# Attention stage: PSUM ring of three banks moved from the first-pass scores to the score/exp path, first pass given two double-bank buffers, semaphore counts redone

A Trainium2 kernel in raw Bass, reviewed for correctness before it was run.

## The reference

~~~python
import numpy as np
import jax
import jax.numpy as jnp
def _softmax(x, axis=-1):
    return jax.nn.softmax(x, axis=axis)
def _gelu(x):
    return jax.nn.gelu(x, approximate=True)
def _silu(x):
    return jax.nn.silu(x)
def _sigmoid(x):
    return jax.nn.sigmoid(x)
def _layernorm(x, axis=-1, eps=1e-05):
    m = jnp.mean(x, axis=axis, keepdims=True)
    v = jnp.var(x, axis=axis, keepdims=True)
    return (x - m) / jnp.sqrt(v + eps)
def _scatter_add(tgt, idx, src, axis=0):
    return tgt.at[idx].add(src)
def _segment_sum(src, seg, n):
    return jax.ops.segment_sum(src, seg, n)
kernel_name = 'mk_seq_postln_d1_jaxref_r4_68da40'
def setup_inputs(seed: int=0):
    np.random.seed(seed)
    _w = jnp.asarray
    def _L0_attn_setup():
        import jax, jax.numpy as jnp
        from jax import lax
        import numpy as np
        import math
        EMBED_DIM = 256
        NUM_HEADS = 16
        REDUCTION = 2
        key = jax.random.key(seed)
        ks = jax.random.split(key, 11)
        B, N, C = (2, 1024, EMBED_DIM)
        s = 1.0 / math.sqrt(C)
        return {'x': jax.random.normal(ks[0], (B, N, C), jnp.float32), 'q_w': jax.random.normal(ks[1], (C, C), jnp.float32) * s, 'q_b': jax.random.normal(ks[2], (C,), jnp.float32) * s, 'k_w': jax.random.normal(ks[3], (C, C), jnp.float32) * s, 'k_b': jax.random.normal(ks[4], (C,), jnp.float32) * s, 'v_w': jax.random.normal(ks[5], (C, C), jnp.float32) * s, 'v_b': jax.random.normal(ks[6], (C,), jnp.float32) * s, 'conv_w': jax.random.normal(ks[7], (C, 1, 3), jnp.float32) * 0.5, 'conv_b': jax.random.normal(ks[8], (C,), jnp.float32) * 0.1, 'out_w': jax.random.normal(ks[9], (C, C), jnp.float32) * s, 'out_b': jax.random.normal(ks[10], (C,), jnp.float32) * s}
    _L0_attn_in = _L0_attn_setup()
    def _L0_ffn_setup():
        import jax, jax.numpy as jnp
        import numpy as np
        B, S, H, F, G = (8, 512, 256, 1024, 128)
        EPS = 1e-05
        def _dequant(q, scales, g):
            K, N = q.shape
            w = (q.astype(jnp.float32) - 128.0).reshape(K // g, g, N) * scales[:, None, :]
            return w.reshape(K, N)
        key = jax.random.key(seed)
        ks = jax.random.split(key, 8)
        x = jax.random.normal(ks[0], (B, S, H), dtype=jnp.float32)
        ln_gamma = jnp.ones((H,), jnp.float32)
        ln_beta = jnp.zeros((H,), jnp.float32)
        fc1_q = jax.random.randint(ks[1], (H, F), 0, 64, dtype=jnp.int32)
        fc2_q = jax.random.randint(ks[2], (F, H), 0, 64, dtype=jnp.int32)
        fc1_scales = jax.random.uniform(ks[3], (H // G, F), jnp.float32) * 0.02 + 0.001
        fc2_scales = jax.random.uniform(ks[4], (F // G, H), jnp.float32) * 0.02 + 0.001
        fc1_bias = jax.random.normal(ks[5], (F,), jnp.float32) * 0.02
        fc2_bias = jax.random.normal(ks[6], (H,), jnp.float32) * 0.02
        return {'x': x, 'ln_gamma': ln_gamma, 'ln_beta': ln_beta, 'fc1_q': fc1_q, 'fc1_scales': fc1_scales, 'fc1_bias': fc1_bias, 'fc2_q': fc2_q, 'fc2_scales': fc2_scales, 'fc2_bias': fc2_bias}
    _L0_ffn_in = _L0_ffn_setup()
    _d = {'L0_attn_x': _L0_attn_in['x'], 'L0_attn_q_w': _L0_attn_in['q_w'], 'L0_attn_q_b': _L0_attn_in['q_b'], 'L0_attn_k_w': _L0_attn_in['k_w'], 'L0_attn_k_b': _L0_attn_in['k_b'], 'L0_attn_v_w': _L0_attn_in['v_w'], 'L0_attn_v_b': _L0_attn_in['v_b'], 'L0_attn_conv_w': _L0_attn_in['conv_w'], 'L0_attn_conv_b': _L0_attn_in['conv_b'], 'L0_attn_out_w': _L0_attn_in['out_w'], 'L0_attn_out_b': _L0_attn_in['out_b'], 'L0_ffn_ln_gamma': _L0_ffn_in['ln_gamma'], 'L0_ffn_ln_beta': _L0_ffn_in['ln_beta'], 'L0_ffn_fc1_q': _L0_ffn_in['fc1_q'], 'L0_ffn_fc1_scales': _L0_ffn_in['fc1_scales'], 'L0_ffn_fc1_bias': _L0_ffn_in['fc1_bias'], 'L0_ffn_fc2_q': _L0_ffn_in['fc2_q'], 'L0_ffn_fc2_scales': _L0_ffn_in['fc2_scales'], 'L0_ffn_fc2_bias': _L0_ffn_in['fc2_bias']}
    _x0 = _d['L0_attn_x']
    _d['L0_attn_x'] = jax.random.normal(jax.random.fold_in(jax.random.key(seed), 1), (8, 2048, 256), dtype=_x0.dtype)
    del _x0
    return _d
def reference(L0_attn_x, L0_attn_q_w, L0_attn_q_b, L0_attn_k_w, L0_attn_k_b, L0_attn_v_w, L0_attn_v_b, L0_attn_conv_w, L0_attn_conv_b, L0_attn_out_w, L0_attn_out_b, L0_ffn_ln_gamma, L0_ffn_ln_beta, L0_ffn_fc1_q, L0_ffn_fc1_scales, L0_ffn_fc1_bias, L0_ffn_fc2_q, L0_ffn_fc2_scales, L0_ffn_fc2_bias):
    def _L0_attn_ref(x, q_w, q_b, k_w, k_b, v_w, v_b, conv_w, conv_b, out_w, out_b):
        import jax, jax.numpy as jnp
        from jax import lax
        import numpy as np
        import math
        EMBED_DIM = 256
        NUM_HEADS = 16
        REDUCTION = 2
        B, N, C = x.shape
        H = NUM_HEADS
        D = C // H
        scale = 1.0 / math.sqrt(D)
        q = x @ q_w.T + q_b
        xd = jnp.transpose(x, (0, 2, 1))
        xd = lax.conv_general_dilated(xd, conv_w, window_strides=(REDUCTION,), padding=[(1, 1)], feature_group_count=C, dimension_numbers=('NCH', 'OIH', 'NCH'))
        xd = xd + conv_b[None, :, None]
        xd = jnp.transpose(xd, (0, 2, 1))
        k = xd @ k_w.T + k_b
        v = xd @ v_w.T + v_b
        Nk = k.shape[1]
        q = q.reshape(B, N, H, D).transpose(0, 2, 1, 3)
        k = k.reshape(B, Nk, H, D).transpose(0, 2, 1, 3)
        v = v.reshape(B, Nk, H, D).transpose(0, 2, 1, 3)
        att = jnp.einsum('bhnd,bhmd->bhnm', q, k) * scale
        att = jax.nn.softmax(att, axis=-1)
        out = jnp.einsum('bhnm,bhmd->bhnd', att, v)
        out = out.transpose(0, 2, 1, 3).reshape(B, N, C)
        return out @ out_w.T + out_b
    def _L0_ffn_ref(x, ln_gamma, ln_beta, fc1_q, fc1_scales, fc1_bias, fc2_q, fc2_scales, fc2_bias):
        import jax, jax.numpy as jnp
        import numpy as np
        B, S, H, F, G = (8, 512, 256, 1024, 128)
        EPS = 1e-05
        def _dequant(q, scales, g):
            K, N = q.shape
            w = (q.astype(jnp.float32) - 128.0).reshape(K // g, g, N) * scales[:, None, :]
            return w.reshape(K, N)
        residual = x
        mu = jnp.mean(x, axis=-1, keepdims=True)
        var = jnp.mean(jnp.square(x - mu), axis=-1, keepdims=True)
        h = (x - mu) * jax.lax.rsqrt(var + EPS) * ln_gamma + ln_beta
        hf = h.reshape(-1, H)
        w1 = _dequant(fc1_q, fc1_scales, G)
        y = hf @ w1 + fc1_bias
        y = jax.nn.silu(y)
        w2 = _dequant(fc2_q, fc2_scales, G)
        z = y @ w2 + fc2_bias
        return residual + 0.5 * z.reshape(residual.shape)
    x = L0_attn_x
    x = _layernorm(x + _L0_attn_ref(x, L0_attn_q_w, L0_attn_q_b, L0_attn_k_w, L0_attn_k_b, L0_attn_v_w, L0_attn_v_b, L0_attn_conv_w, L0_attn_conv_b, L0_attn_out_w, L0_attn_out_b), axis=-1)
    x = _layernorm(x + _L0_ffn_ref(x, L0_ffn_ln_gamma, L0_ffn_ln_beta, L0_ffn_fc1_q, L0_ffn_fc1_scales, L0_ffn_fc1_bias, L0_ffn_fc2_q, L0_ffn_fc2_scales, L0_ffn_fc2_bias), axis=-1)
    return x
_drawn_inputs = setup_inputs
def setup_inputs(seed=0):
    import zlib
    import numpy as np
    out = dict(_drawn_inputs(seed))
    spreads = {'L0_ffn_ln_gamma': (1.0, 0.2), 'L0_ffn_ln_beta': (0.0, 0.1)}
    factors = {'L0_attn_q_b': 26.569,
     'L0_attn_k_b': 200.0,
     'L0_attn_v_b': 3.293,
     'L0_attn_conv_b': 2.745,
     'L0_attn_out_b': 2.714,
     'L0_ffn_fc1_bias': 63.989,
     'L0_ffn_fc2_bias': 200.0}
    for name, (base, spread) in spreads.items():
        noise = np.random.default_rng([zlib.crc32(name.encode()), seed]).standard_normal(out[name].shape)
        drawn = base * np.exp(spread * noise) if base else spread * noise
        out[name] = jnp.asarray(drawn.astype(out[name].dtype))
    for name, factor in factors.items():
        out[name] = (out[name] * factor).astype(out[name].dtype)
    return out
~~~

## The kernel before

This version passed the check below.

Parts that the change does not touch are left out, as marked.

~~~python
from contextlib import ExitStack
import concourse.bass as bass
from concourse import mybir
F32 = mybir.dt.float32
F32R = mybir.dt.float32r
I32 = mybir.dt.int32
ALU = mybir.AluOpType
ACT = mybir.ActivationFunctionType
AX = mybir.AxisListType
P = 128
B, N, C = 8, 2048, 256
H, D = 16, 16
NK = N // 2
F = 1024
QB = 512
NB = B * N // QB
BPB = N // QB
CC = C // P
FC = F // P
TT = QB // P
KB = QB // 2
KT = NK // P
G = 4
HG = H // G
KROWS = 3 * D
HALF = P // 2
VC = 2 * D
DEN = NB * H // P
STEPS = G * KT
LEAD = 12
EPS = 1e-5
QB_C, KB_C, VB_C, CB_C, GA_C, BE_C, CW_C, B1_C = 0, 2, 4, 6, 8, 10, 12, 18
NCOLS = B1_C + FC
OB_R, B2_R, S1_R, S2_R = 0, C, 2 * C, 2 * C + CC * F
NROWS = S2_R + FC * C
def build_layer(nc, x, wq_t, wk_t, wv_t, wo_t, w1_q, w2_q, cols, rows, out):
    x_blk = x.rearrange("(n t p) c -> n p t c", t=TT, p=P)
    out_blk = out.rearrange("(n t p) c -> n p t c", t=TT, p=P)
    scratch = lambda name, shape: nc.dram_tensor(name, shape, F32, kind="Internal").ap()
# ... lines 40 to 46 left out
    with ExitStack() as whole:
        keep = lambda name, shape, dt=F32: whole.enter_context(nc.sbuf_tensor(name, shape, dt))
# ... lines 49 to 58 left out
        with ExitStack() as until_finish:
            room = lambda name, shape, dt=F32: until_finish.enter_context(nc.sbuf_tensor(name, shape, dt))
# ... lines 61 to 64 left out
            q_loaded = [until_finish.enter_context(nc.semaphore(f"q_loaded{g}")) for g in range(G)]
            kv_loaded = [until_finish.enter_context(nc.semaphore(f"kv_loaded{g}")) for g in range(G)]
# ... lines 67 to 70 left out
def stage(nc):
    ctx = ExitStack()
    sb = lambda name, shape, dt=F32: ctx.enter_context(nc.sbuf_tensor(name, shape, dt))
    ps = lambda name, shape: ctx.enter_context(nc.psum_tensor(name, shape, F32))
    sem = lambda name: ctx.enter_context(nc.semaphore(name))
    return ctx, sb, ps, sem
def load_q(sp, e, n, g):
    for h in range(2):
        for r, src in enumerate((e["q_hi_d"], e["q_hi_d"], e["q_lo_d"])):
            heads = src[n][g * HG * D:(g + 1) * HG * D, :].rearrange("(a h d) t -> h d a t", h=2, d=D)
            at = h * HALF + r * D
            sp.dma_start(e["q_s"][g][at:at + D, :, :].bitcast(F32), heads[h]).then_inc(e["q_loaded"][g], 16)
def load_kv(sp, e, b, g):
    for h in range(2):
        for r, src in enumerate((e["k_hi_d"], e["k_lo_d"], e["k_hi_d"])):
            heads = src[b][g * HG * D:(g + 1) * HG * D, :].rearrange("(a h d) t -> h d a t", h=2, d=D)
            at = h * HALF + r * D
            sp.dma_start(e["k_s"][g][at:at + D, :, :].bitcast(F32), heads[h]).then_inc(e["kv_loaded"][g], 16)
    vs = e["v_d"][b].rearrange("(t p) c -> p t c", p=P)[:, :, g * HG * VC:(g + 1) * HG * VC]
    sp.dma_start(e["v_s"][g][:, :, :, :].rearrange("p t h c -> p t (h c)"), vs).then_inc(e["kv_loaded"][g], 16)
def setup(nc, e):
# ... lines 92 to 94 left out
    with ctx:
# ... lines 96 to 108 left out
        FH = FC // 2
# ... lines 110 to 131 left out
        def _(pool):
            pool.memset(ones[:, :], 1.0).then_inc(consts, 1)
            pool.memset(half[:, :], 0.5).then_inc(consts, 1)
            pool.memset(minus_half[:, :], -0.5).then_inc(consts, 1)
            pool.memset(ident[:, :], 0.0).then_inc(masked, 1)
            pool.wait_ge(masked, 1)
            pool.affine_select(out=ident[:, :], in_=ident[:, :], compare_op=ALU.not_equal, fill=1.0, base=0,
# ... lines 139 to 148 left out
        @block.scalar
        def _(act):
            act.wait_ge(w2_loaded, 3 * 16)
            for k in (0, FH):
                nc.scalar.activation(w2_s[:, k:k + FH, :], w2_s[:, k:k + FH, :], ACT.Copy, scale=0.25)\
                    .then_inc(scaled, 1)
        @block.tensor
        def _(pe):
            pe.wait_ge(consts, 3)
            pe.wait_ge(small_loaded, 2 * 16)
            pe.matmul(b2_ps[:, :], half[:, :], row[:, B2_R:B2_R + C], start=True, stop=True).then_inc(bias_up, 1)
            pe.wait_ge(w1_up, CC)
            for f in range(FC):
                for c in range(CC):
                    last = pe.matmul(b1_ps[:, f:f + 1], w1_f[:, c, f * P:(f + 1) * P], col[:, BE_C + c:BE_C + c + 1],
                                     start=c == 0, stop=c == CC - 1)
            last.then_inc(b1_done, 1)
            pe.wait_ge(vb_up, CC)
            pe.wait_ge(wo_loaded, 16)
            for c in range(CC):
                pe.matmul(ob_ps[:, :], vb_wide[:, c, :], wo[:, c, :], start=c == 0, stop=False)
            pe.matmul(ob_ps[:, :], ones[0:1, :], row[:, OB_R:OB_R + C], start=False, stop=True).then_inc(bias_up, 1)
        @block.vector
        def _(dve):
# ... lines 173 to 203 left out
def project(nc, e):
    x_blk, col, ident, wq, wk, wv, qb_scaled = (
        e[k] for k in ("x_blk", "col", "ident", "wq", "wk", "wv", "qb_scaled"))
    q_hi_d, q_lo_d, k_hi_d, k_lo_d, v_d = (e[k] for k in ("q_hi_d", "q_lo_d", "k_hi_d", "k_lo_d", "v_d"))
    ctx, sb, ps, sem = stage(nc)
    with ctx:
        two = range(2)
# ... lines 211 to 220 left out
        v_f = [sb(f"v_f{i}", [P, KB // P, H, VC]) for i in two]
        xt_ps = [ps(f"xt_ps{c}", [P, QB]) for c in range(CC)]
        q_ps = [ps(f"q_ps{c}", [P, QB]) for c in range(CC)]
        k_ps, v_ps = ps("k_ps", [P, CC, KB]), ps("v_ps", [P, KB // P, C])
        x_loaded = [sem(f"x_loaded{j}") for j in range(BPB)]
        stored = [sem(f"stored{i}") for i in two]
        turned, xt_up, edge_up, acc_up, conv_up = (sem(n) for n in ("turned", "xt_up", "edge_up", "acc_up", "conv_up"))
        q_mm, k_mm, v_mm = sem("q_mm"), sem("k_mm"), sem("v_mm")
        q_up, k_up, v_up = sem("q_up"), sem("k_up"), sem("v_up")
        hi_up, lo_up, ones_up = sem("hi_up"), sem("lo_up"), sem("ones_up")
        begun = sem("sp_begun1")
        ST = 5 * 16
# ... lines 233 to 243 left out
        def _(sp):
            def load(b, j):
                sp.dma_start(x_in[j][:, :, :], x_blk[BPB * b + j]).then_inc(x_loaded[j], 16)
            def store(b, j):
# ... lines 248 to 254 left out
                sp.dma_start(by_row(q_lo_d[m]), q_lo[i][:, :, :].bitcast(F32)).then_inc(stored[i], 16)
                keys = slice(j * KB, (j + 1) * KB)
                sp.dma_start(by_row(k_hi_d[b])[:, :, keys], k_hi[i][:, :, :].bitcast(F32)).then_inc(stored[i], 16)
                sp.dma_start(by_row(k_lo_d[b])[:, :, keys], k_lo[i][:, :, :].bitcast(F32)).then_inc(stored[i], 16)
                sp.dma_start(by_row(v_d[b][keys, :]), v_f[i][:, :, :, :].rearrange("p t h c -> p t (h c)"))\
                    .then_inc(stored[i], 16)
            sp.sem_inc(begun, 1)
            for given in (edge_up, conv_up, k_up, *stored):
                sp.sem_inc(given, 1)
            sp.sem_inc(v_mm, 2)
            sp.sem_inc(q_mm, 1 + CC)
            sp.sem_inc(lo_up, 3)
            sp.sem_inc(v_up, 3)
            for j in range(BPB):
                load(0, j)
            with sp.Fori(0, B - 1) as b:
                for j in range(BPB):
                    sp.wait_ge(turned, CC * (BPB * b + j + 1))
                    sp.wait_ge(begun, 1)
                    load(b + 1, j)
# ... lines 275 to 284 left out
        def _(pe):
            def turn(b, j):
                m, i = BPB * b + j, j % 2
                pe.wait_ge(x_loaded[j % BPB], 16 * (b + j // BPB + 1))
                for c in range(CC):
                    pe.wait_ge(xt_up, CC * m + c + 1)
                    for t in range(TT):
                        last = pe.transpose(xt_ps[c][:, t * P:(t + 1) * P], x_in[j % BPB][:, t, c * P:(c + 1) * P],
                                            ident[:, :])
                    last.then_inc(turned, 1)
            def products(b, j):
                m, i = BPB * b + j, j % 2
                pe.wait_ge(xt_up, CC * m + 2 * CC)
                for h in range(CC):
                    pe.wait_ge(q_up, CC * m + h + 1)
                    for c in range(CC):
                        last = pe.matmul(q_ps[h][:, :], wq[:, c, h * P:(h + 1) * P], x_t[i][:, c, 1:QB + 1],
                                         start=c == 0, stop=c == CC - 1)
                    last.then_inc(q_mm, 1)
                pe.wait_ge(conv_up, 1 + CC * m + CC)
                pe.wait_ge(k_up, 1 + CC * m)
                for h in range(CC):
                    for c in range(CC):
                        last = pe.matmul(k_ps[:, h, :], wk[:, c, h * P:(h + 1) * P], conv[i][:, c, :],
                                         start=c == 0, stop=c == CC - 1)
                last.then_inc(k_mm, 1)
                pe.wait_ge(v_up, 3 + 2 * m)
                for t in range(KB // P):
                    for c in range(CC):
                        last = pe.matmul(v_ps[:, t, :], conv[i][:, c, t * P:(t + 1) * P], wv[:, c, :],
                                         start=c == 0, stop=c == CC - 1)
                last.then_inc(v_mm, 1)
            turn(0, 0)
            each_block(pe, turn, products)
        @block.scalar
        def _(act):
            def turned_out(b, j):
                m, i = BPB * b + j, j % 2
                act.wait_ge(q_mm, 1 + CC * m)
                act.wait_ge(edge_up, 1 + m)
                for c in range(CC):
                    act.wait_ge(turned, CC * m + c + 1)
                    nc.scalar.activation(x_t[i][:, c, 1:QB + 1], xt_ps[c][:, :], ACT.Copy).then_inc(xt_up, 1)
            def products_out(b, j):
                m, i = BPB * b + j, j % 2
                act.wait_ge(lo_up, 1 + 2 * m)
                for h in range(CC):
                    act.wait_ge(q_mm, 1 + CC * m + h + 1 + CC)
                    nc.scalar.activation(q_f[i][:, h, :], q_ps[h][:, :], ACT.Identity,
                                         bias=qb_scaled[:, h:h + 1], scale=float(D) ** -0.5).then_inc(q_up, 1)
                act.wait_ge(k_mm, m + 1)
                for h in range(CC):
                    nc.scalar.activation(k_f[i][:, h, :], k_ps[:, h, :], ACT.Identity,
                                         bias=col[:, KB_C + h:KB_C + h + 1]).then_inc(k_up, 1)
                act.wait_ge(stored[i], 1 + BPB * ST // 2 * b + ST * (j // 2))
                act.wait_ge(v_mm, 1 + m + 2)
                nc.scalar.activation(v_f[i][:, :, :, 0:D], v_ps[:, :, :].rearrange("p t (h d) -> p t h d", h=H),
                                     ACT.Copy).then_inc(v_up, 2)
            act.sem_inc(xt_up, CC)
            act.sem_inc(q_up, CC)
            act.wait_ge(ones_up, 2)
            turned_out(0, 0)
            each_block(act, turned_out, products_out)
        @block.vector
        def _(dve):
            def convolve(b, j):
                m, i = BPB * b + j, j % 2
                dve.wait_ge(conv_up, 1 + CC * m)
                if j % BPB == 0:
                    dve.memset(x_t[i][:, :, 0:1], 0.0).then_inc(edge_up, 1)
                else:
                    dve.tensor_copy(x_t[i][:, :, 0:1], x_t[1 - i][:, :, QB:QB + 1]).then_inc(edge_up, 1)
                dve.wait_ge(edge_up, 1 + m + 1)
# ... lines 358 to 363 left out
                for c in range(CC):
                    dve.wait_ge(acc_up, 2 * CC * m + c + 1)
                    dve.scalar_tensor_tensor(out=acc[1][:, c, :], in0=x_t[i][:, c, 1:QB:2], scalar=w(c, 1),
                                             in1=acc[0][:, c, :], op0=ALU.mult, op1=ALU.add).then_inc(acc_up, 1)
                for c in range(CC):
                    dve.wait_ge(acc_up, 2 * CC * m + CC + c + 1)
                    dve.scalar_tensor_tensor(out=conv[i][:, c, :], in0=x_t[i][:, c, 2:QB + 1:2], scalar=w(c, 2),
                                             in1=acc[1][:, c, :], op0=ALU.mult, op1=ALU.add).then_inc(conv_up, 1)
            def upper_halves(b, j):
                m, i = BPB * b + j, j % 2
                dve.wait_ge(stored[i], 1 + BPB * ST // 2 * b + ST * (j // 2))
                dve.wait_ge(q_up, CC * m + 2 * CC)
                dve.tensor_copy(q_hi[i][:, :, :], q_f[i][:, :, :]).then_inc(hi_up, 1)
                dve.wait_ge(k_up, 1 + CC * m + CC)
                dve.tensor_copy(k_hi[i][:, :, :], k_f[i][:, :, :]).then_inc(hi_up, 1)
            convolve(0, 0)
            each_block(dve, convolve, upper_halves)
        @block.gpsimd
        def _(pool):
            for i in two:
                pool.memset(v_f[i][:, :, :, :], 1.0).then_inc(ones_up, 1)
            with pool.Fori(0, B) as b:
                for j in range(BPB):
                    m, i = BPB * b + j, j % 2
                    pool.wait_ge(stored[i], 1 + BPB * ST // 2 * b + ST * (j // 2))
                    pool.wait_ge(hi_up, 2 * m + 1)
                    pool.tensor_tensor(q_lo[i][:, :, :], q_f[i][:, :, :], q_hi[i][:, :, :].bitcast(F32),
                                       ALU.subtract).then_inc(lo_up, 1)
                    pool.wait_ge(hi_up, 2 * m + 2)
                    pool.tensor_tensor(k_lo[i][:, :, :], k_f[i][:, :, :], k_hi[i][:, :, :].bitcast(F32),
                                       ALU.subtract).then_inc(lo_up, 1)
def attention(nc, e):
    o_d, all_dens, all_rdens, ident, q_s, k_s, v_s, q_loaded, kv_loaded = (
        e[k] for k in ("o_d", "all_dens", "all_rdens", "ident", "q_s", "k_s", "v_s", "q_loaded", "kv_loaded"))
    ctx, sb, ps, sem = stage(nc)
    with ctx:
        two, groups = range(2), range(G)
        RING = 3
        probs = [sb(f"probs{i}", [P, HG, QB]) for i in two]
        half_max = [sb(f"half_max{i}", [P, TT * HG, 2]) for i in two]
        neg_max = [sb(f"neg_max{i}", [P, TT * HG]) for i in two]
        max_row = [sb(f"max_row{i}", [TT * HG, P], F32R) for i in two]
        o_sb = [sb(f"o_sb{i}", [P, QB]) for i in two]
        dens, rdens = [sb(f"dens{k}", [P, QB]) for k in range(DEN - 1)], [sb(f"rdens{k}", [P, QB]) for k in range(DEN - 1)]
        score_ps = [ps(f"score_ps{i}", [P, 2, QB]) for i in two]
        spare_ps = [ps(f"spare_ps{i}", [P, QB]) for i in range(RING)]
        pv_ps = ps("pv_ps", [P, QB])
        m_loaded = [sem(f"m_loaded{g}") for g in groups]
        o_stored = [sem(f"o_stored{i}") for i in two]
        first_mm, first_used, maxed, turned, row_up = (
            sem(n) for n in ("first_mm", "first_used", "maxed", "max_turned", "row_up"))
        scored, exped, pv_done, o_up = (sem(n) for n in ("scored", "exped", "pv_done", "o_up"))
        den_loaded, rden_up, rden_stored = sem("early_den_loaded"), sem("early_rden_up"), sem("early_rden_stored")
        begun = sem("sp_begun2")
        QL, KVL, ML, OS = 6 * 16, 7 * 16, 2 * 16, 16
        half_rows = range(2)
        TURN = (2 * KT - LEAD) % KT
        def bank(s, u):
            return spare_ps[(4 * s + u + (s - TURN - 1 + KT) // KT) % RING]
        assert (4 * STEPS + G) % RING == 0
        block = ctx.enter_context(nc.Block())
        @block.sync
        def _(sp):
            def load_max(n, g):
                sp.wait_ge(row_up, 1 + G * n + g + 1)
                sp.wait_ge(begun, 1)
                for h in half_rows:
                    at = h * HALF + KROWS
                    row = q_s[g][at:at + 1, :, :].rearrange("p a (t q) -> p (a t) q", t=TT)
                    sp.dma_start(row.bitcast(F32), max_row[g % 2][h * 2 * TT:(h + 1) * 2 * TT, :].bitcast(F32))\
                        .then_inc(m_loaded[g], 16)
            def one_block(n, refill, next_kv):
                for g in groups:
                    if g + 1 < G:
                        load_max(n, g + 1)
                    elif refill:
                        load_max(n + 1, 0)
                    if refill:
                        if next_kv is None:
                            sp.wait_ge(scored, 2 * (STEPS * n + KT * (g + 1)))
                        else:
                            sp.wait_ge(pv_done, STEPS * n + KT * (g + 1) + 2)
                            sp.wait_ge(begun, 1)
                            load_kv(sp, e, next_kv, g)
                            sp.wait_ge(kv_loaded[g], KVL * (next_kv + 1))
                        sp.wait_ge(begun, 1)
                        load_q(sp, e, n + 1, g)
                    sp.wait_ge(o_up, 1 + G * n + g + 1)
                    sp.wait_ge(begun, 1)
                    heads = o_d[n][g * HG:(g + 1) * HG, :, :].rearrange("h c t -> (h c) t")
                    sp.dma_start(heads, o_sb[g % 2][:, :]).then_inc(o_stored[g % 2], 16)
            sp.sem_inc(begun, 1)
            for given in (*o_stored, *m_loaded, o_up, row_up):
                sp.sem_inc(given, 1)
            for g in groups[1:]:
                load_kv(sp, e, 0, g)
                load_q(sp, e, 0, g)
            load_max(0, 0)
            with sp.Fori(0, B - 1) as b:
                for j in range(BPB):
                    one_block(BPB * b + j, True, b + 1 if j == BPB - 1 else None)
            for j in range(BPB - 1):
                one_block(BPB * (B - 1) + j, True, None)
            for i in two:
                sp.wait_ge(o_stored[i], 1 + OS * (DEN - 1) * P // H * G // 2)
            for k in range(DEN - 1):
                sp.dma_start(dens[k][:, :], all_dens[k]).then_inc(den_loaded, 16)
            one_block(NB - 1, False, None)
            sp.wait_ge(rden_up, DEN - 1)
            for k in range(DEN - 1):
                sp.dma_start(all_rdens[k], rdens[k][:, :]).then_inc(rden_stored, 16)
            sp.wait_ge(rden_stored, 16 * (DEN - 1))
            for i in two:
                sp.wait_ge(o_stored[i], 1 + OS * NB * G // 2)
        @block.tensor
        def _(pe):
            def first(n, part, keys):
                g, r = part // KT % G, part % KT
                n1 = n + part // STEPS
                if r == 0 and keys == 0:
                    pe.wait_ge(q_loaded[g], QL * (n1 + 1))
                    if isinstance(n1, int) and n1 == 0:
                        pe.wait_ge(kv_loaded[g], KVL)
                t, a, u = r // 2, r % 2, 2 * keys + 1
                s = part - LEAD
                behind_turn = s % KT == TURN + 1 and s > TURN - KT
                if behind_turn and keys == 1:
                    pe.wait_ge(row_up, 1 + G * n + (s - TURN - 1 + KT) // KT + 1)
                near = s % KT == TURN + 1 and keys == 0
                pe.wait_ge(first_used, 4 * (STEPS * n + part) + u + 1 + near)
                for h in half_rows:
                    at = slice(h * HALF, h * HALF + KROWS)
                    pe.matmul(bank(s, 2 * keys + h)[:, :], q_s[g][at, a, t * P:(t + 1) * P],
                              k_s[g][at, a, keys * 512:(keys + 1) * 512], start=True, stop=True)\
                        .then_inc(first_mm, 1)
            def turn_max(n, s, more):
                g = (s - TURN) // KT + 1
                pe.wait_ge(maxed, G * n + g + 1)
                pe.wait_ge(first_used, 4 * STEPS * n + (4 * (s + LEAD) + 2 if more else 4 * STEPS) + RING)
                pe.transpose(bank(s, 4)[0:TT * HG, 0:P], neg_max[g % 2][:, :], ident[:, :]).then_inc(turned, 1)
            def scores(n, s, a):
                n, s = (n + 1, 0) if s == STEPS else (n, s)
                g, t = s // KT, s % KT
                if t == 0 and a == 0:
                    pe.wait_ge(m_loaded[g], 1 + ML * (n + 1))
                pe.wait_ge(exped, 2 * (STEPS * n + s) + a + 1)
                for h in half_rows:
                    at = slice(h * HALF, h * HALF + KROWS + 1)
                    last = pe.matmul(score_ps[a][:, h, :], k_s[g][at, a, t * P:(t + 1) * P],
                                     q_s[g][at, a, :], start=True, stop=True)
                last.then_inc(scored, 1)
            def weigh(n, s):
                g, t = s // KT, s % KT
                if t == 0:
                    pe.wait_ge(o_up, 1 + G * n + g)
                pe.wait_ge(exped, 2 * (STEPS * n + s) + 4)
                for h in range(HG):
                    last = pe.matmul(pv_ps[h * VC:(h + 1) * VC, :], v_s[g][:, t, h, :], probs[s % 2][:, h, :],
                                     start=t == 0, stop=t == KT - 1)
                last.then_inc(pv_done, 1)
            def one_block(n, more):
                for s in range(STEPS):
                    ahead = more or s + LEAD < STEPS
                    follow = more or s + 1 < STEPS
                    for a in half_rows:
                        if ahead:
                            first(n, s + LEAD, a)
                        if follow:
                            scores(n, s + 1, a)
                    weigh(n, s)
                    if s % KT == TURN and (more or s + KT < STEPS):
                        turn_max(n, s, more or s + LEAD < STEPS)
            pe.sem_inc(first_used, RING)
            pe.sem_inc(exped, 2)
            for part in range(LEAD):
                for keys in half_rows:
                    first(0, part, keys)
                if part - LEAD == TURN - KT:
                    turn_max(0, part - LEAD, True)
            scores(0, 0, 0)
            scores(0, 0, 1)
            with pe.Fori(0, NB - 1) as n:
                one_block(n, True)
            one_block(NB - 1, False)
        @block.scalar
        def _(act):
            def exps(n, s):
                n, s = (n + 1, 0) if s == STEPS else (n, s)
                k = STEPS * n + s
                for a in range(2):
                    if a == 0:
                        act.wait_ge(pv_done, k + 1)
                    act.wait_ge(scored, 2 * k + a + 1)
                    nc.scalar.activation(probs[s % 2][:, 2 * a:2 * a + 2, :], score_ps[a][:, :, :], ACT.Exp)\
                        .then_inc(exped, 1)
            def one_block(n, more):
                for s in range(STEPS):
                    if more or s + 1 < STEPS:
                        exps(n, s + 1)
                    if s % KT == KT - 1:
                        g = s // KT
                        act.wait_ge(o_stored[g % 2], 1 + OS * 2 * n + OS * (g // 2))
                        act.wait_ge(pv_done, STEPS * n + s + 1 + 2)
                        nc.scalar.activation(o_sb[g % 2][:, :], pv_ps[:, :], ACT.Copy).then_inc(o_up, 1)
            act.sem_inc(pv_done, 2)
            exps(0, 0)
            with act.Fori(0, NB - 1) as n:
                one_block(n, True)
            one_block(NB - 1, False)
        @block.vector
        def _(dve):
            def maxima(n, part):
                g, r = part // KT % G, part % KT
                t, a = r // 2, r % 2
                for u in range(4):
                    h, keys = u % 2, u // 2
                    i = 4 * (STEPS * n + part) + u
                    dve.wait_ge(first_mm, i + 1)
                    c = (2 * h + a) * TT + t
                    dve.reduce_max(half_max[g % 2][:, c, keys:keys + 1], bank(part - LEAD, u)[:, :], AX.X)\
                        .then_inc(first_used, 1)
                if r == KT - 1:
                    dve.wait_ge(first_used, 4 * (STEPS * n + part + 1) + RING)
                    dve.tensor_reduce(neg_max[g % 2][:, :], half_max[g % 2][:, :, :], AX.X, ALU.max, negate=True)\
                        .then_inc(maxed, 1)
            def rows(n, s):
                g = (s - TURN) // KT + 1
                n, g = (n + 1, 0) if g == G else (n, g)
                slot, full = (g - 2, n + 1) if g >= 2 else (g + 2, n)
                dve.wait_ge(m_loaded[slot], 1 + ML * full)
                dve.wait_ge(turned, G * n + g + 1)
                dve.tensor_copy(max_row[g % 2][:, :], bank(s, 4)[0:TT * HG, 0:P]).then_inc(row_up, 1)
            def one_block(n, more):
                for s in range(STEPS):
                    if more or s + LEAD < STEPS:
                        maxima(n, s + LEAD)
                    if s % KT == TURN and (more or s + KT < STEPS):
                        rows(n, s)
            for part in range(LEAD):
                maxima(0, part)
                if part - LEAD == TURN - KT:
                    rows(0, part - LEAD)
            with dve.Fori(0, NB - 1) as n:
                one_block(n, True)
            one_block(NB - 1, False)
            dve.wait_ge(den_loaded, 16 * (DEN - 1))
            for k in range(DEN - 1):
                dve.reciprocal(rdens[k][:, :], dens[k][:, :]).then_inc(rden_up, 1)
def finish(nc, e):
    x_blk, out_blk, o_d, rden_d, all_dens, all_rdens, ident, wo = (
        e[k] for k in ("x_blk", "out_blk", "o_d", "rden_d", "all_dens", "all_rdens", "ident", "wo"))
    w1_hi, w1_lo, w2_hi, w2_lo, b1, b1_half, ob, b2_half, minus_half = (
        e[k] for k in ("w1_hi", "w1_lo", "w2_hi", "w2_lo", "b1", "b1_half", "ob", "b2_half", "minus_half"))
    ctx, sb, ps, sem = stage(nc)
    with ctx:
        two = range(2)
        RING = 4
        UNROLL = 4
        x_in = [sb(f"x_res{i}", [P, TT, C]) for i in two]
        num = [sb(f"num{i}", [P, CC, QB]) for i in two]
        rden = [sb(f"rden{i}", [P, CC, QB]) for i in two]
        r1, x1, hid, r3 = (sb(name, [P, TT, C]) for name in ("r1", "x1", "hid", "r3"))
        x1_b2 = [sb(f"x1_b2_{i}", [P, TT, C]) for i in range(UNROLL)]
        h_hi, h_lo = sb("h_hi", [P, CC, QB], F32R), sb("h_lo", [P, CC, QB], F32R)
        tanh, y = [sb(f"tanh{i}", [P, QB]) for i in two], [sb(f"y{i}", [P, QB]) for i in two]
        act_f = [sb(f"act_f{i}", [P, QB]) for i in range(RING)]
        a_hi = [sb(f"a_hi{i}", [P, FC, QB], F32R) for i in two]
        a_lo = [sb(f"a_lo{i}", [P, FC, QB], F32R) for i in two]
        y_out = [sb(f"y_out{i}", [P, TT, C]) for i in two]
        dens, rdens = sb("last_dens", [P, QB]), sb("last_rdens", [P, QB])
        stats = [sb(f"stats{i}", [P, TT, 6]) for i in range(3)]
        mv = [sb(f"mv{i}", [P, TT, 2]) for i in range(3)]
        var_e = [sb(f"var_e{i}", [P, TT]) for i in range(3)]
        rstd = [sb(f"rstd{i}", [P, TT]) for i in range(3)]
        proj_ps = [ps(f"proj_ps{i}", [P, 2, C]) for i in two]
        ht_ps = [ps(f"ht_ps{c}", [P, QB]) for c in range(CC)]
        fc1_ps = [ps(f"fc1_ps{i}", [P, QB]) for i in two]
        fc2_ps = [ps(f"fc2_ps{i}", [P, 2, C]) for i in two]
        den_loaded, rden_stored = sem("den_loaded"), sem("rden_stored")
        in_loaded = [sem(f"in_loaded{i}") for i in two]
# ... lines 644 to 652 left out
        LD = (1 + 2 * CC) * 16
        SN = 2 * TT + 1
        FIRST, LAST = -2, NB + 1
        TURNS = (NB - 4) // UNROLL
        block = ctx.enter_context(nc.Block())
        class Round:
            def __init__(self, i, k):
                self.i, self.k, self.n = i, k, UNROLL * i + 2 + k
            def has(self, d):
                return not isinstance(self.i, int) or 0 <= self.n + d < NB
            def buf(self, d, count=2):
                return (2 + self.k + d) % count
            def pair(self, d):
                return 2 * self.i + (2 + self.k + d) // 2
        def rounds(eng, body):
            for n in range(FIRST, 2):
# ... lines 669 to 675 left out
        def _(sp):
# ... lines 677 to 683 left out
            def body(r):
                n = r.n
                if r.has(0) and r.has(2):
                    sp.wait_ge(r1_up, 2 * n + 3)
                    sp.wait_ge(sp_begun, 1)
                    load(n + 2, r.buf(2))
                if r.has(-2):
                    sp.wait_ge(y_up, 1 + TT * n - TT)
                    sp.wait_ge(sp_begun, 1)
                    sp.dma_start(out_blk[n - 2], y_out[r.buf(-2)][:, :, :]).then_inc(out_stored[r.buf(-2)], 16)
            sp.sem_inc(sp_begun, 1)
            for given in (fc1_mm, ht_mm, *out_stored, hlo_up, r1_up, r3_up, x1b_up, y_up):
                sp.sem_inc(given, 1)
            sp.sem_inc(fc2_mm, 3)
            for j in two:
                load(j, j)
# ... lines 700 to 707 left out
        def _(pe):
            def project_out(n, j):
                pe.wait_ge(attn_up, n + 1)
                pe.wait_ge(r1_up, 1 + 2 * n)
                for t in range(TT):
                    for c in range(CC):
                        last = pe.matmul(proj_ps[t // 2][:, t % 2, :], num[j][:, c, t * P:(t + 1) * P], wo[:, c, :],
                                         start=c == 0, stop=c == CC - 1)
                    if t % 2:
                        last.then_inc(proj_mm, 1)
            def turn_hidden(n):
                pe.wait_ge(hid_up, TT * n + TT)
                pe.wait_ge(hlo_up, 1 + CC * n)
                for c in range(CC):
                    for t in range(TT):
                        last = pe.transpose(ht_ps[c][:, t * P:(t + 1) * P], hid[:, t, c * P:(c + 1) * P], ident[:, :])
                    last.then_inc(ht_mm, 1)
            def fc1(n, f):
                if f == 0:
# ... lines 727 to 730 left out
                for i, (w, h, c) in enumerate(pairs):
                    last = pe.matmul(fc1_ps[f % 2][:, :], w[:, c, cut], h[:, c, :], start=i == 0,
                                     stop=i == len(pairs) - 1)
                last.then_inc(fc1_mm, 1)
            def fc2(n, j, part):
                if part == 0:
                    pe.wait_ge(alo_up, FC * n + FC + RING)
                    pe.wait_ge(r3_up, 1 + 2 * n)
                t, half = part // 2, part % 2
                cut = slice(t * P, (t + 1) * P)
                for f in range(half * FC // 2, (half + 1) * FC // 2):
                    for i, (a, w) in enumerate(((a_hi, w2_hi), (a_hi, w2_lo), (a_lo, w2_hi))):
                        last = pe.matmul(fc2_ps[t // 2][:, t % 2, :], a[j][:, f, cut], w[:, f, :],
                                         start=f == 0 and i == 0, stop=f == FC - 1 and i == 2)
                if part % 4 == 3:
                    last.then_inc(fc2_mm, 1)
            def body(r):
                n = r.n
                for f in range(FC):
                    if r.has(0):
                        fc1(n, f)
                    if f == 0 and r.has(1):
                        project_out(n + 1, r.buf(1))
                    if f == FC - 1 and r.has(1):
                        turn_hidden(n + 1)
                    if r.has(-1):
                        for part in {FC - 2: (), FC - 1: (FC - 2, FC - 1)}.get(f, (f,)):
                            fc2(n - 1, r.buf(-1), part)
            rounds(pe, body)
        @block.scalar
        def _(act):
            def hidden_hi(n):
                act.wait_ge(fc1_mm, 1 + FC * n)
                for c in range(CC):
                    act.wait_ge(ht_mm, 1 + CC * n + c + 1)
                    nc.scalar.activation(h_hi[:, c, :], ht_ps[c][:, :], ACT.Copy).then_inc(hhi_up, 1)
            def body(r):
                n = r.n
                if r.has(0):
                    for f in range(FC):
                        act.wait_ge(act_up, FC * n + f + 1)
                        act.wait_ge(fc1_mm, 1 + FC * n + f + 1)
                        nc.scalar.activation(tanh[f % 2][:, :], fc1_ps[f % 2][:, :], ACT.Tanh,
                                             bias=b1_half[:, f:f + 1], scale=0.5).then_inc(pre_up, 1)
                        nc.scalar.activation(y[f % 2][:, :], fc1_ps[f % 2][:, :], ACT.Identity,
                                             bias=b1[:, f:f + 1]).then_inc(pre_up, 1)
                if r.has(1):
                    hidden_hi(n + 1)
            act.sem_inc(pre_up, 4)
            act.sem_inc(act_up, 2)
            rounds(act, body)
        @block.vector
        def _(dve):
# ... lines 784 to 814 left out
            def activate(n, j, f):
                dve.wait_ge(alo_up, FC * n + f + 1)
                dve.wait_ge(pre_up, FC * 2 * n + 2 * f + 2 + 4)
                dve.scalar_tensor_tensor(out=act_f[f % RING][:, :], in0=tanh[f % 2][:, :], scalar=1.0,
                                         in1=y[f % 2][:, :], op0=ALU.add, op1=ALU.mult).then_inc(act_up, 1)
                if f == 0:
                    dve.wait_ge(fc2_mm, 2 * n + 1)
                dve.wait_ge(act_up, FC * n + f + 3)
                dve.tensor_copy(a_hi[j][:, f, :], act_f[f % RING][:, :]).then_inc(ahi_up, 1)
            def body(r):
                n = r.n
# ... lines 826 to 898 left out
def kernel(L0_attn_x, L0_attn_q_w, L0_attn_q_b, L0_attn_k_w, L0_attn_k_b, L0_attn_v_w, L0_attn_v_b, L0_attn_conv_w,
# ... lines 900 to 921 left out
    args = {k: nc.dram_tensor(k + "_in", v.shape, mybir.dt.from_np(v.dtype), kind="ExternalInput").ap()
            for k, v in arrays.items()}
    out = nc.dram_tensor("y_out_d", (B * N, C), F32, kind="ExternalOutput").ap()
# ... lines 925 to 928 left out
~~~

## The change

The change redistributes the attention stage's PSUM. The first pass, which finds row maxima, now gets two two-bank buffers, so that one `reduce_max` covers both heads of a key half. The second-pass scores move to a ring of three single banks, and `exp` runs per head over that ring. The transposed maxima borrow one ring slot between step `TURN + 1` and step `AFTER`, and the waits on `exped`, `first_used`, `scored` and `row_up` are recounted to match.

~~~diff
--- before.py
+++ after.py
@@ -399,15 +399,15 @@
     with ctx:
         two, groups = range(2), range(G)
         RING = 3
         probs = [sb(f"probs{i}", [P, HG, QB]) for i in two]
-        half_max = [sb(f"half_max{i}", [P, TT * HG, 2]) for i in two]
+        half_max = [sb(f"half_max{i}", [P, 2, 2 * TT, 2]) for i in two]
         neg_max = [sb(f"neg_max{i}", [P, TT * HG]) for i in two]
         max_row = [sb(f"max_row{i}", [TT * HG, P], F32R) for i in two]
         o_sb = [sb(f"o_sb{i}", [P, QB]) for i in two]
         dens, rdens = [sb(f"dens{k}", [P, QB]) for k in range(DEN - 1)], [sb(f"rdens{k}", [P, QB]) for k in range(DEN - 1)]
-        score_ps = [ps(f"score_ps{i}", [P, 2, QB]) for i in two]
-        spare_ps = [ps(f"spare_ps{i}", [P, QB]) for i in range(RING)]
+        score_ps = [ps(f"score_ps{i}", [P, QB]) for i in range(RING)]
+        first_ps = [ps(f"first_ps{i}", [P, 2, NK // 2]) for i in two]
         pv_ps = ps("pv_ps", [P, QB])
         m_loaded = [sem(f"m_loaded{g}") for g in groups]
         o_stored = [sem(f"o_stored{i}") for i in two]
         first_mm, first_used, maxed, turned, row_up = (
@@ -417,10 +417,11 @@
         begun = sem("sp_begun2")
         QL, KVL, ML, OS = 6 * 16, 7 * 16, 2 * 16, 16
         half_rows = range(2)
         TURN = (2 * KT - LEAD) % KT
+        AFTER = TURN + 2
         def bank(s, u):
-            return spare_ps[(4 * s + u + (s - TURN - 1 + KT) // KT) % RING]
+            return score_ps[(4 * s + u + (s - AFTER + KT) // KT) % RING]
         assert (4 * STEPS + G) % RING == 0
         block = ctx.enter_context(nc.Block())
         @block.sync
         def _(sp):
@@ -439,9 +440,9 @@
                     elif refill:
                         load_max(n + 1, 0)
                     if refill:
                         if next_kv is None:
-                            sp.wait_ge(scored, 2 * (STEPS * n + KT * (g + 1)))
+                            sp.wait_ge(scored, 4 * (STEPS * n + KT * (g + 1)))
                         else:
                             sp.wait_ge(pv_done, STEPS * n + KT * (g + 1) + 2)
                             sp.wait_ge(begun, 1)
                             load_kv(sp, e, next_kv, g)
@@ -483,41 +484,40 @@
                 if r == 0 and keys == 0:
                     pe.wait_ge(q_loaded[g], QL * (n1 + 1))
                     if isinstance(n1, int) and n1 == 0:
                         pe.wait_ge(kv_loaded[g], KVL)
-                t, a, u = r // 2, r % 2, 2 * keys + 1
-                s = part - LEAD
-                behind_turn = s % KT == TURN + 1 and s > TURN - KT
-                if behind_turn and keys == 1:
-                    pe.wait_ge(row_up, 1 + G * n + (s - TURN - 1 + KT) // KT + 1)
-                near = s % KT == TURN + 1 and keys == 0
-                pe.wait_ge(first_used, 4 * (STEPS * n + part) + u + 1 + near)
+                t, a = r // 2, r % 2
+                pe.wait_ge(first_used, 2 * (STEPS * n + part) + keys + 1)
                 for h in half_rows:
                     at = slice(h * HALF, h * HALF + KROWS)
-                    pe.matmul(bank(s, 2 * keys + h)[:, :], q_s[g][at, a, t * P:(t + 1) * P],
-                              k_s[g][at, a, keys * 512:(keys + 1) * 512], start=True, stop=True)\
-                        .then_inc(first_mm, 1)
-            def turn_max(n, s, more):
+                    last = pe.matmul(first_ps[keys][:, h, :], q_s[g][at, a, t * P:(t + 1) * P],
+                                     k_s[g][at, a, keys * 512:(keys + 1) * 512], start=True, stop=True)
+                last.then_inc(first_mm, 1)
+            def turn_max(n, s):
                 g = (s - TURN) // KT + 1
                 pe.wait_ge(maxed, G * n + g + 1)
-                pe.wait_ge(first_used, 4 * STEPS * n + (4 * (s + LEAD) + 2 if more else 4 * STEPS) + RING)
-                pe.transpose(bank(s, 4)[0:TT * HG, 0:P], neg_max[g % 2][:, :], ident[:, :]).then_inc(turned, 1)
+                if s > 0:
+                    pe.wait_ge(exped, 4 * (STEPS * n + s + 1) + 2 + RING)
+                pe.transpose(bank(s + 1, 4)[0:TT * HG, 0:P], neg_max[g % 2][:, :], ident[:, :]).then_inc(turned, 1)
             def scores(n, s, a):
                 n, s = (n + 1, 0) if s == STEPS else (n, s)
                 g, t = s // KT, s % KT
                 if t == 0 and a == 0:
                     pe.wait_ge(m_loaded[g], 1 + ML * (n + 1))
-                pe.wait_ge(exped, 2 * (STEPS * n + s) + a + 1)
+                behind_turn = t == AFTER
+                if behind_turn and a == 1:
+                    pe.wait_ge(row_up, 1 + G * n + g + 2)
+                near = behind_turn and a == 0
+                pe.wait_ge(exped, 4 * (STEPS * n + s) + 2 * a + 2 + near)
                 for h in half_rows:
                     at = slice(h * HALF, h * HALF + KROWS + 1)
-                    last = pe.matmul(score_ps[a][:, h, :], k_s[g][at, a, t * P:(t + 1) * P],
-                                     q_s[g][at, a, :], start=True, stop=True)
-                last.then_inc(scored, 1)
+                    pe.matmul(bank(s, 2 * a + h)[:, :], k_s[g][at, a, t * P:(t + 1) * P],
+                              q_s[g][at, a, :], start=True, stop=True).then_inc(scored, 1)
             def weigh(n, s):
                 g, t = s // KT, s % KT
                 if t == 0:
                     pe.wait_ge(o_up, 1 + G * n + g)
-                pe.wait_ge(exped, 2 * (STEPS * n + s) + 4)
+                pe.wait_ge(exped, 4 * (STEPS * n + s + 1) + RING)
                 for h in range(HG):
                     last = pe.matmul(pv_ps[h * VC:(h + 1) * VC, :], v_s[g][:, t, h, :], probs[s % 2][:, h, :],
                                      start=t == 0, stop=t == KT - 1)
                 last.then_inc(pv_done, 1)
@@ -531,16 +531,16 @@
                         if follow:
                             scores(n, s + 1, a)
                     weigh(n, s)
                     if s % KT == TURN and (more or s + KT < STEPS):
-                        turn_max(n, s, more or s + LEAD < STEPS)
-            pe.sem_inc(first_used, RING)
-            pe.sem_inc(exped, 2)
+                        turn_max(n, s)
+            pe.sem_inc(first_used, 2)
+            pe.sem_inc(exped, RING)
             for part in range(LEAD):
                 for keys in half_rows:
                     first(0, part, keys)
                 if part - LEAD == TURN - KT:
-                    turn_max(0, part - LEAD, True)
+                    turn_max(0, part - LEAD)
             scores(0, 0, 0)
             scores(0, 0, 1)
             with pe.Fori(0, NB - 1) as n:
                 one_block(n, True)
@@ -549,14 +549,12 @@
         def _(act):
             def exps(n, s):
                 n, s = (n + 1, 0) if s == STEPS else (n, s)
                 k = STEPS * n + s
-                for a in range(2):
-                    if a == 0:
-                        act.wait_ge(pv_done, k + 1)
-                    act.wait_ge(scored, 2 * k + a + 1)
-                    nc.scalar.activation(probs[s % 2][:, 2 * a:2 * a + 2, :], score_ps[a][:, :, :], ACT.Exp)\
-                        .then_inc(exped, 1)
+                act.wait_ge(pv_done, k + 1)
+                for u in range(HG):
+                    act.wait_ge(scored, 4 * k + u + 1)
+                    nc.scalar.activation(probs[s % 2][:, u, :], bank(s, u)[:, :], ACT.Exp).then_inc(exped, 1)
             def one_block(n, more):
                 for s in range(STEPS):
                     if more or s + 1 < STEPS:
                         exps(n, s + 1)
@@ -574,26 +572,24 @@
         def _(dve):
             def maxima(n, part):
                 g, r = part // KT % G, part % KT
                 t, a = r // 2, r % 2
-                for u in range(4):
-                    h, keys = u % 2, u // 2
-                    i = 4 * (STEPS * n + part) + u
-                    dve.wait_ge(first_mm, i + 1)
-                    c = (2 * h + a) * TT + t
-                    dve.reduce_max(half_max[g % 2][:, c, keys:keys + 1], bank(part - LEAD, u)[:, :], AX.X)\
+                for keys in half_rows:
+                    dve.wait_ge(first_mm, 2 * (STEPS * n + part) + keys + 1)
+                    dve.reduce_max(half_max[g % 2][:, :, a * TT + t, keys], first_ps[keys][:, :, :], AX.X)\
                         .then_inc(first_used, 1)
                 if r == KT - 1:
-                    dve.wait_ge(first_used, 4 * (STEPS * n + part + 1) + RING)
-                    dve.tensor_reduce(neg_max[g % 2][:, :], half_max[g % 2][:, :, :], AX.X, ALU.max, negate=True)\
+                    dve.wait_ge(first_used, 2 * (STEPS * n + part + 1) + 2)
+                    halves = half_max[g % 2][:, :, :, :].rearrange("p h c k -> p (h c) k")
+                    dve.tensor_reduce(neg_max[g % 2][:, :], halves, AX.X, ALU.max, negate=True)\
                         .then_inc(maxed, 1)
             def rows(n, s):
                 g = (s - TURN) // KT + 1
                 n, g = (n + 1, 0) if g == G else (n, g)
                 slot, full = (g - 2, n + 1) if g >= 2 else (g + 2, n)
                 dve.wait_ge(m_loaded[slot], 1 + ML * full)
                 dve.wait_ge(turned, G * n + g + 1)
-                dve.tensor_copy(max_row[g % 2][:, :], bank(s, 4)[0:TT * HG, 0:P]).then_inc(row_up, 1)
+                dve.tensor_copy(max_row[g % 2][:, :], bank(s + 1, 4)[0:TT * HG, 0:P]).then_inc(row_up, 1)
             def one_block(n, more):
                 for s in range(STEPS):
                     if more or s + LEAD < STEPS:
                         maxima(n, s + LEAD)
~~~

## The check

The check is the build for the chip, then a run in the instruction-level simulator with its race detector on. The run must end, and the outputs must be finite and agree with the reference within bounds. The ways it can end:

A. it passes
B. a data race: two accesses to the same memory (SBUF, PSUM or DRAM) that nothing orders, a PSUM bank conflict among them
C. a semaphore race: a wait that different increments can meet, or an increment or clear that is not ordered with a wait and can change what the wait sees
D. deadlock or hang: instructions wait on each other for ever, whether the build finds the cycle, the simulator stops, or the run times out
E. NaN or inf turns up in an output or on the way
F. wrong values: finite, but they differ from the reference by more than the check allows
G. a read of memory that was never written or still holds another tile's data, or an access out of bounds
H. the build refuses the kernel: no space, an operand or instruction that the hardware rules do not allow, or a check of the builder such as low-precision accumulation
I. the chip stops the program with an error

## The review, before the run

Constants: KT=8, G=4, STEPS=32, LEAD=12, NB=32, TURN=4, AFTER=6, RING=3.

**PSUM space.** `first_ps` takes 2×2 banks, `score_ps` 3 and `pv_ps` 1, which makes 8. Each matmul output is 512 fp32, one bank. This fits.

**`first_ps`.** PE writes and DVE reads. Use i = 2·(STEPS·n+part)+keys waits `first_used >= i+1`. With the seed of 2, that means use i-2 has been reduced. `first_mm` is incremented once, on the second head's matmul, and DVE waits i+1. Safe.

**`half_max`.** The old column was `(2*h+a)*TT+t`. The new `[P, 2, 2*TT, 2]` indexed `[:, :, a*TT+t, keys]` gives the same layout. The output of `reduce_max` is [P, 2] from [P, 2, 512]. The final reduce waits `2*(STEPS*n+part+1)+2`, which covers every partial. Safe.

**Score ring, ordinary step.** `scores(k, a)` writes units 4k+2a and 4k+2a+1. It overwrites units up to 4k+2a-2, so it needs 4k+2a-1 exps, and 3 more for the seed. The code waits for 4k+2a+2. Safe.

**Ring around the turn.**
- Step 5 uses slots 20–23, the transpose `bank(s+1, 4)` is slot 24, and step 6 starts at 25.
- The transpose overwrites slot 21 (step 5, u=1), so it needs 22 exps. The wait is 4·5+2+RING. Safe.
- Step 6 with a=0 overwrites slots 22 and 23, so it needs 24+3=27. The wait is 4·6+2+1=27. Safe.
- Step 6 with a=1 overwrites slots 24 and 25, so it needs the row copy and 25+3=28. It waits 28 and `row_up`.
- A block uses 132 slots, divisible by 3, so the ring closes.

**Prologue turn (s=-4).** `bank(-3, 4)` is -9 mod 3 = 0, the bank of `scores(0,0,0)`. That call waits `m_loaded[0]`, which follows `load_max(0,0)`, which waits for the row copy. Ordered.

**`probs`, `pv_ps`, `scored`.** `weigh` waits 4(k+1)+RING, so all four exps are done. `exps` still waits `pv_done` before reusing a buffer. The SP wait scales to 4 per step, matching four `then_inc(scored, 1)`. The interleaving of scores, exps and `weigh` makes progress, since `exps` of step s+1 needs only `weigh(s-1)`.

**`row_up`, the place that deserves the least trust.** The wait moved from `first` to `scores`:

`if behind_turn and a == 1: pe.wait_ge(row_up, 1 + G * n + g + 2)`

In a steady block, s=6, 14, 22 and 30 wait for rows 4n+2 to 4n+5. These come from the turns at s=4, 12, 20 and 28, so the counts match.

The last block is different. Both PE and DVE guard the turn with `s % KT == TURN and (more or s + KT < STEPS)`. With `more` False, s=28 gives 36 < 32, so there is no fourth turn. The scores, however, run under `follow = more or s + 1 < STEPS` up to step 31. `scores(31, 30, 1)` therefore executes with g=3 and t=6=AFTER.

- Wait value: 1 + 4·31 + 3 + 2 = 130.
- Increments: 1 from SP, 1 from the prologue row, 31·4=124 from the loop, and 3 in the last block. The total is 129.

Nothing else increments `row_up`. The last legitimate wait, `load_max(31, 3)`, asks for exactly 129.

The old code was spared. There the wait sat in `first`, which in the last block runs only for s+LEAD<32, so s stops at 19. The turn-related wait fell only on s=5 and s=13.

PE therefore stops in step 29 of the final block, before the second pair of score matmuls for step 30. ACT then waits on `scored`, SP on `o_up`, and none of them can raise `row_up`.

**Earlier failures.** No unordered access, illegal operand or unwritten read turned up in the preceding 31 blocks. Semaphore maxima (about 4099) equal those the old `first_used` reached. Exp inputs still carry the subtracted maximum row, so numerics are unchanged.

A 3%, B 2%, C 1%, D 91%, E 0.5%, F 1%, G 0.5%, H 1%, I 0%.

Forecast: D

## The result

The version deadlocked.

~~~text
DeadlockException: Deadlock detected!
simulate(): machine quiescent with 7 timeline(s) still parked — deadlock:
  core 0 I-2169: parked on SemWait { wait: SyncWait { sync_type: semaphore, id: 159, ant_name: Some("o_up"), wait_mode: sem_ge_imm, wait_value: Some(129), wait_reg: None }, receive_overhead_ns: 0 }
  core 0 I-3878: parked on SemWait { wait: SyncWait { sync_type: semaphore, id: 155, ant_name: Some("row_up"), wait_mode: sem_ge_imm, wait_value: Some(130), wait_reg: None }, receive_overhead_ns: 12 }
  core 0 I-4891: parked on SemWait { wait: SyncWait { sync_type: semaphore, id: 156, ant_name: Some("scored"), wait_mode: sem_ge_imm, wait_value: Some(4091), wait_reg: None }, receive_overhead_ns: 8 }
  core 0 I-4893: parked on DeviceAcquire { device: Engine { engine: Activation, component: WAIT_STAGE }, role: OTHER, parts: DeviceParts { mask: 65535, mode: 0 } }
  core 0 I-4895: parked on DeviceAcquire { device: Engine { engine: Activation, component: WAIT_STAGE }, role: OTHER, parts: DeviceParts { mask: 65535, mode: 0 } }
  core 0 I-5502: parked on SemWait { wait: SyncWait { sync_type: semaphore, id: 97, ant_name: Some("barrier_Pool_Activation_PE_DVE_SP_release"), wait_mode: sem_ge_imm, wait_value: Some(1), wait_reg: None }, receive_overhead_ns: 11 }
  core 0 I-5506: parked on SemWait { wait: SyncWait { sync_type: semaphore, id: 96, ant_name: Some("barrier_Pool_Activation_PE_DVE_SP_gather"), wait_mode: sem_ge_imm, wait_value: Some(4), wait_reg: None }, receive_overhead_ns: 8 }
  The program has branches, so an instruction said to be still to come may never run.
  Core 0: PE is stuck at I-3878 (EventSemaphore, just before kernel.py:513): row_up (Sem155) is 129 and must be >= 130. Everything found on this core that adds to it has run; DVE I-5488 (TensorCopy, kernel.py:591) is the last in program order.
  Core 0: PL is stuck at I-5506 (EventSemaphore, just before kernel.py:883): barrier_Pool_Activation_PE_DVE_SP_gather (Sem96) is 1 and must be >= 4. SP I-5503 (Drain, just after kernel.py:475) would add 1, but comes 7 instructions after I-2169, where SP is stuck; 6 more instructions would add to it.
  Core 0: DVE is stuck at I-5502 (EventSemaphore, just before kernel.py:856): barrier_Pool_Activation_PE_DVE_SP_release (Sem97) is 0 and must be >= 1. PL I-5507 (EventSemaphore, just before kernel.py:883) would add 4, but comes 1 instruction after I-5506, where PL is stuck; 1 more instruction would add to it.
[cut]
~~~

## The repair

A later version passed the same check. Against the failing version:

~~~diff
--- before.py
+++ after.py
@@ -492,25 +492,25 @@
                     last = pe.matmul(first_ps[keys][:, h, :], q_s[g][at, a, t * P:(t + 1) * P],
                                      k_s[g][at, a, keys * 512:(keys + 1) * 512], start=True, stop=True)
                 last.then_inc(first_mm, 1)
             def turn_max(n, s):
                 g = (s - TURN) // KT + 1
                 pe.wait_ge(maxed, G * n + g + 1)
                 if s > 0:
                     pe.wait_ge(exped, 4 * (STEPS * n + s + 1) + 2 + RING)
                 pe.transpose(bank(s + 1, 4)[0:TT * HG, 0:P], neg_max[g % 2][:, :], ident[:, :]).then_inc(turned, 1)
-            def scores(n, s, a):
+            def scores(n, s, a, more):
                 n, s = (n + 1, 0) if s == STEPS else (n, s)
                 g, t = s // KT, s % KT
                 if t == 0 and a == 0:
                     pe.wait_ge(m_loaded[g], 1 + ML * (n + 1))
                 behind_turn = t == AFTER
-                if behind_turn and a == 1:
+                if behind_turn and a == 1 and (more or s + KT - 2 < STEPS):
                     pe.wait_ge(row_up, 1 + G * n + g + 2)
                 near = behind_turn and a == 0
                 pe.wait_ge(exped, 4 * (STEPS * n + s) + 2 * a + 2 + near)
                 for h in half_rows:
                     at = slice(h * HALF, h * HALF + KROWS + 1)
                     pe.matmul(bank(s, 2 * a + h)[:, :], k_s[g][at, a, t * P:(t + 1) * P],
                               q_s[g][at, a, :], start=True, stop=True).then_inc(scored, 1)
             def weigh(n, s):
                 g, t = s // KT, s % KT
@@ -523,31 +523,31 @@
                 last.then_inc(pv_done, 1)
             def one_block(n, more):
                 for s in range(STEPS):
                     ahead = more or s + LEAD < STEPS
                     follow = more or s + 1 < STEPS
                     for a in half_rows:
                         if ahead:
                             first(n, s + LEAD, a)
                         if follow:
-                            scores(n, s + 1, a)
+                            scores(n, s + 1, a, more)
                     weigh(n, s)
                     if s % KT == TURN and (more or s + KT < STEPS):
                         turn_max(n, s)
             pe.sem_inc(first_used, 2)
             pe.sem_inc(exped, RING)
             for part in range(LEAD):
                 for keys in half_rows:
                     first(0, part, keys)
                 if part - LEAD == TURN - KT:
                     turn_max(0, part - LEAD)
-            scores(0, 0, 0)
-            scores(0, 0, 1)
+            scores(0, 0, 0, True)
+            scores(0, 0, 1, True)
             with pe.Fori(0, NB - 1) as n:
                 one_block(n, True)
             one_block(NB - 1, False)
         @block.scalar
         def _(act):
             def exps(n, s):
                 n, s = (n + 1, 0) if s == STEPS else (n, s)
                 k = STEPS * n + s
                 act.wait_ge(pv_done, k + 1)
~~~

## Which parts matter

Each of these was run through the same check:

- the repair without its part at lines 507 to 507 (from `if behind_turn and a == 1:`) of the failing version: deadlocked, as before

## Why

`row_up` counts copies of a transposed maximum row out of the PSUM ring. Four sites matter. PE makes the transpose in `turn_max`, and DVE makes the copy and the increment in `rows`. SP waits in `load_max`, and PE waits again before it writes over the borrowed ring bank.

PE and DVE both guard the turn with `if s % KT == TURN and (more or s + KT < STEPS):`. With TURN = 4, KT = 8 and STEPS = 32, a block with `more` True has turns at s = 4, 12, 20 and 28. In the last block `more` is False. s = 28 fails the guard, since 36 is not below 32, so that block has only three turns.

The change moved PE's protective wait into `scores`:

`if behind_turn and a == 1: pe.wait_ge(row_up, 1 + G * n + g + 2)`

`behind_turn` is true at t = AFTER = 6, so for s = 6, 14, 22 and 30. In the last block `scores` runs under `follow = more or s + 1 < STEPS`, so it still reaches s = 30, in the iteration s = 29. That wait has no turn behind it.

- The wait asks for 1 + 4·31 + 3 + 2 = 130.
- The increments are 1 from SP's seed, 1 from the prologue row, 31·4 = 124 from the loop and 3 in the last block. The total is 129.

The tool reports exactly this: "row_up (Sem155) is 129 and must be >= 130", and everything that adds to it has run. In code order, DVE's last `rows` call lies before its reciprocals and its barrier, and DVE has reached the barrier. So no cycle holds this wait: the missing increment does not exist.

The other parked engines follow.
- PE stops before the second pair of matmuls of step 30. ACT waits for `scored` 4091 = 4·1022 + 2 + 1, where 1022 = 32·31 + 30. That is head 2 of that step.
- ACT adds to `o_up` for g = 3 only after later exps and `pv_done`. SP waits for 1 + 4·31 + 3 + 1 = 129.
- The barrier waits at the end of the stage are behind these.

The old version kept the wait in `first`, which in the last block runs only for s + LEAD < 32. Its turn-related waits there fell on s = 5 and s = 13, both with a turn behind them.

The decisive line of the repair is `if behind_turn and a == 1 and (more or s + KT - 2 < STEPS):`. The matching turn lies two steps earlier, so `s + KT - 2` in `scores` is the `s + KT` of the turn's own guard. It keeps the wait at s = 6, 14 and 22 and drops it at s = 30. Without this part the kernel deadlocked as before. The other edits only pass `more` into `scores`. They change no wait, but the guard cannot name the flag without them (not run apart).

This is a cure. At s = 30 of the last block no transpose occupies the ring, so there is no copy to wait for. The second pair writes slots 126 and 127 of the block. Slot 123 was never used, so their banks last held exps 117 and 120. The `exped` wait of 124 per block, less the seed of 3, covers exps 0 to 120.

The repair leaves the ring formula, `first_ps` and `half_max` alone. The evidence does not say whether a different form of the guard, or giving the last block a dummy fourth row, would also pass.

## On a chip

The fault would harm a chip too: PE would wait for ever on a semaphore value that nothing in the program supplies, and the run would end in the execution timeout. This rests on the count of increments in the code and on the Trainium skill's "Debugging Trainium Hangs", which lists unsatisfiable semaphore waits among the causes of hangs; no chip run is shown.

## The review in hindsight

The review was right, and the tool confirmed its count of 129 against 130. The step that decided it was to compare the guard on the producer, `s % KT == TURN and (more or s + KT < STEPS)`, with the guard on the consumer, `follow = more or s + 1 < STEPS`, in the call `one_block(NB - 1, False)` and not only in the steady loop. In the steady loop all four waits match, as the review says; only the last block shows the missing turn. It then counted 129 increments against a wait of 130, and named step 29 of the final block and the second pair of matmuls for step 30. The `scored` value 4091 in the message bears this out.

Explaining why the old placement was spared, because `first` stops at s = 19 in the last block, also pointed at the moved wait and not at the ring arithmetic, which the review had closed. No real flaw is visible in the review against the result.

## What to carry to other kernels

When a wait moves from one function to another, compare the guard under which the new place runs with the guard under which the increment runs, in the peeled first and last blocks as well as in the steady loop. Count the total increments over the whole program and compare them with the largest value any wait asks for. For a wait that protects a borrowed buffer, check its condition against the one under which the buffer is borrowed, shifted by the distance between the two steps: a wait without a borrow behind it may never be met, and a borrow without such a wait needs its order from elsewhere, as the prologue's comes here through `m_loaded[0]`.
